# Rescheduling of the attention step lists: lead fractions, layer-0 P·V product placement, and work carried across the layer 0 to layer 1 boundary

A Trainium2 kernel in raw Bass, reviewed for correctness before it was run.

## The reference

~~~python
import numpy as np
import jax
import jax.numpy as jnp
def _softmax(x, axis=-1):
    return jax.nn.softmax(x, axis=axis)
def _gelu(x):
    return jax.nn.gelu(x, approximate=True)
def _silu(x):
    return jax.nn.silu(x)
def _sigmoid(x):
    return jax.nn.sigmoid(x)
def _layernorm(x, axis=-1, eps=1e-05):
    m = jnp.mean(x, axis=axis, keepdims=True)
    v = jnp.var(x, axis=axis, keepdims=True)
    return (x - m) / jnp.sqrt(v + eps)
def _scatter_add(tgt, idx, src, axis=0):
    return tgt.at[idx].add(src)
def _segment_sum(src, seg, n):
    return jax.ops.segment_sum(src, seg, n)
kernel_name = 'mk_seq_postln_d2_jaxref_r8_320b33'
def setup_inputs(seed: int=0):
    np.random.seed(seed)
    _w = jnp.asarray
    def _L0_attn_setup():
        import jax, jax.numpy as jnp
        import numpy as np
        D_MODEL, N_HEADS, N_KV, HEAD_DIM, D_LAT = (128, 8, 2, 128, 32)
        N_REP = N_HEADS // N_KV
        B, T = (2, 256)
        key = jax.random.key(seed)
        ks = jax.random.split(key, 8)
        s = lambda fan_in: 1.0 / np.sqrt(fan_in)
        return {'x': jax.random.normal(ks[0], (B, T, D_MODEL), jnp.float32), 'wq': jax.random.normal(ks[1], (D_MODEL, N_HEADS * HEAD_DIM), jnp.float32) * s(D_MODEL), 'wk_down': jax.random.normal(ks[2], (D_MODEL, N_KV * D_LAT), jnp.float32) * s(D_MODEL), 'wv_down': jax.random.normal(ks[3], (D_MODEL, N_KV * D_LAT), jnp.float32) * s(D_MODEL), 'wk_up': jax.random.normal(ks[4], (D_LAT, HEAD_DIM), jnp.float32) * s(D_LAT), 'wv_up': jax.random.normal(ks[5], (D_LAT, HEAD_DIM), jnp.float32) * s(D_LAT), 'wo': jax.random.normal(ks[6], (N_HEADS * HEAD_DIM, D_MODEL), jnp.float32) * s(N_HEADS * HEAD_DIM)}
    _L0_attn_in = _L0_attn_setup()
    def _L0_ffn_setup():
        import jax, jax.numpy as jnp
        import numpy as np
        BLOCK = 16
        _GRID = jnp.array([0.0, 0.5, 1.0, 1.5, 2.0, 3.0, 4.0, 6.0], dtype=jnp.float32)
        _MID = jnp.array([0.25, 0.75, 1.25, 1.75, 2.5, 3.5, 5.0], dtype=jnp.float32)
        def fp4_quant_dequant(x):
            shape = x.shape
            xb = x.reshape(shape[:-1] + (shape[-1] // BLOCK, BLOCK))
            scale = jnp.max(jnp.abs(xb), axis=-1, keepdims=True) / 6.0
            scale = jnp.maximum(scale, jnp.float32(1e-12))
            xn = xb / scale
            idx = jnp.searchsorted(_MID, jnp.abs(xn))
            q = _GRID[idx] * jnp.sign(xn) * scale
            return q.reshape(shape)
        def fp4_linear(x, w):
            xq = fp4_quant_dequant(x)
            wq = fp4_quant_dequant(w)
            return jnp.einsum('bsk,nk->bsn', xq, wq)
        key = jax.random.key(seed)
        k1, k2, k3, k4 = jax.random.split(key, 4)
        H, I = (128, 352)
        x = jax.random.normal(k1, (4, 512, H), dtype=jnp.float32)
        w_gate = jax.random.normal(k2, (I, H), dtype=jnp.float32) * 0.02
        w_up = jax.random.normal(k3, (I, H), dtype=jnp.float32) * 0.02
        w_down = jax.random.normal(k4, (H, I), dtype=jnp.float32) * 0.02
        return {'x': x, 'w_gate': w_gate, 'w_up': w_up, 'w_down': w_down}
    _L0_ffn_in = _L0_ffn_setup()
    def _L1_attn_setup():
        import jax, jax.numpy as jnp
        import numpy as np
        B, N, D = (2, 256, 128)
        H, G = (16, 4)
        HD = D // H
        key = jax.random.key(seed)
        ks = jax.random.split(key, 9)
        s = 0.02
        return {'x': jax.random.normal(ks[0], (B, N, D), dtype=jnp.float32), 'Wq': jax.random.normal(ks[1], (D, D), dtype=jnp.float32) * s, 'bq': jax.random.normal(ks[2], (D,), dtype=jnp.float32) * s, 'Wk': jax.random.normal(ks[3], (G * HD, D), dtype=jnp.float32) * s, 'bk': jax.random.normal(ks[4], (G * HD,), dtype=jnp.float32) * s, 'Wv': jax.random.normal(ks[5], (G * HD, D), dtype=jnp.float32) * s, 'bv': jax.random.normal(ks[6], (G * HD,), dtype=jnp.float32) * s, 'Wo': jax.random.normal(ks[7], (D, D), dtype=jnp.float32) * s, 'bo': jax.random.normal(ks[8], (D,), dtype=jnp.float32) * s}
    _L1_attn_in = _L1_attn_setup()
    def _L1_ffn_setup():
        import jax, jax.numpy as jnp
        import numpy as np
        THRESHOLD = 0.1
        key = jax.random.key(seed)
        k1, k2, k3 = jax.random.split(key, 3)
        B, S, D, E = (4, 512, 128, 8)
        inputs = jax.random.normal(k1, (B, S, D), dtype=jnp.float32)
        gate_w = jax.random.normal(k2, (D, E), dtype=jnp.float32) * 0.02
        gate_b = jnp.zeros((E,), dtype=jnp.float32)
        expert_w = jax.random.normal(k3, (E, D, D), dtype=jnp.float32) * 0.02
        expert_b = jnp.zeros((E, D), dtype=jnp.float32)
        return {'inputs': inputs, 'gate_w': gate_w, 'gate_b': gate_b, 'expert_w': expert_w, 'expert_b': expert_b}
    _L1_ffn_in = _L1_ffn_setup()
    _d = {'L0_attn_x': _L0_attn_in['x'], 'L0_attn_wq': _L0_attn_in['wq'], 'L0_attn_wk_down': _L0_attn_in['wk_down'], 'L0_attn_wv_down': _L0_attn_in['wv_down'], 'L0_attn_wk_up': _L0_attn_in['wk_up'], 'L0_attn_wv_up': _L0_attn_in['wv_up'], 'L0_attn_wo': _L0_attn_in['wo'], 'L0_ffn_w_gate': _L0_ffn_in['w_gate'], 'L0_ffn_w_up': _L0_ffn_in['w_up'], 'L0_ffn_w_down': _L0_ffn_in['w_down'], 'L1_attn_Wq': _L1_attn_in['Wq'], 'L1_attn_bq': _L1_attn_in['bq'], 'L1_attn_Wk': _L1_attn_in['Wk'], 'L1_attn_bk': _L1_attn_in['bk'], 'L1_attn_Wv': _L1_attn_in['Wv'], 'L1_attn_bv': _L1_attn_in['bv'], 'L1_attn_Wo': _L1_attn_in['Wo'], 'L1_attn_bo': _L1_attn_in['bo'], 'L1_ffn_gate_w': _L1_ffn_in['gate_w'], 'L1_ffn_gate_b': _L1_ffn_in['gate_b'], 'L1_ffn_expert_w': _L1_ffn_in['expert_w'], 'L1_ffn_expert_b': _L1_ffn_in['expert_b']}
    _x0 = _d['L0_attn_x']
    _d['L0_attn_x'] = jax.random.normal(jax.random.fold_in(jax.random.key(seed), 1), (1, 2048, 128), dtype=_x0.dtype)
    del _x0
    return _d
def reference(L0_attn_x, L0_attn_wq, L0_attn_wk_down, L0_attn_wv_down, L0_attn_wk_up, L0_attn_wv_up, L0_attn_wo, L0_ffn_w_gate, L0_ffn_w_up, L0_ffn_w_down, L1_attn_Wq, L1_attn_bq, L1_attn_Wk, L1_attn_bk, L1_attn_Wv, L1_attn_bv, L1_attn_Wo, L1_attn_bo, L1_ffn_gate_w, L1_ffn_gate_b, L1_ffn_expert_w, L1_ffn_expert_b):
    def _L0_attn_ref(x, wq, wk_down, wv_down, wk_up, wv_up, wo):
        import jax, jax.numpy as jnp
        import numpy as np
        D_MODEL, N_HEADS, N_KV, HEAD_DIM, D_LAT = (128, 8, 2, 128, 32)
        N_REP = N_HEADS // N_KV
        B, T = (2, 256)
        Bq, Tq, _ = x.shape
        scale = HEAD_DIM ** (-0.5)
        q = (x @ wq).reshape(Bq, Tq, N_KV, N_REP, HEAD_DIM)
        k_lat = (x @ wk_down).reshape(Bq, Tq, N_KV, D_LAT)
        v_lat = (x @ wv_down).reshape(Bq, Tq, N_KV, D_LAT)
        k = jnp.einsum('bkhl,ld->bkhd', k_lat, wk_up)
        v = jnp.einsum('bkhl,ld->bkhd', v_lat, wv_up)
        scores = jnp.einsum('bqhrd,bkhd->bhrqk', q, k) * scale
        causal = jnp.tril(jnp.ones((Tq, Tq), dtype=bool))
        scores = jnp.where(causal, scores, jnp.finfo(scores.dtype).min)
        probs = jax.nn.softmax(scores, axis=-1)
        y = jnp.einsum('bhrqk,bkhd->bqhrd', probs, v)
        y = y.reshape(Bq, Tq, N_HEADS * HEAD_DIM)
        return y @ wo
    def _L0_ffn_ref(x, w_gate, w_up, w_down):
        import jax, jax.numpy as jnp
        import numpy as np
        BLOCK = 16
        _GRID = jnp.array([0.0, 0.5, 1.0, 1.5, 2.0, 3.0, 4.0, 6.0], dtype=jnp.float32)
        _MID = jnp.array([0.25, 0.75, 1.25, 1.75, 2.5, 3.5, 5.0], dtype=jnp.float32)
        def fp4_quant_dequant(x):
            shape = x.shape
            xb = x.reshape(shape[:-1] + (shape[-1] // BLOCK, BLOCK))
            scale = jnp.max(jnp.abs(xb), axis=-1, keepdims=True) / 6.0
            scale = jnp.maximum(scale, jnp.float32(1e-12))
            xn = xb / scale
            idx = jnp.searchsorted(_MID, jnp.abs(xn))
            q = _GRID[idx] * jnp.sign(xn) * scale
            return q.reshape(shape)
        def fp4_linear(x, w):
            xq = fp4_quant_dequant(x)
            wq = fp4_quant_dequant(w)
            return jnp.einsum('bsk,nk->bsn', xq, wq)
        gate = fp4_linear(x, w_gate)
        y = fp4_linear(x, w_up)
        h = jax.nn.silu(gate) * y
        return fp4_linear(h, w_down)
    def _L1_attn_ref(x, Wq, bq, Wk, bk, Wv, bv, Wo, bo):
        import jax, jax.numpy as jnp
        import numpy as np
        B, N, D = (2, 256, 128)
        H, G = (16, 4)
        HD = D // H
        b, n, d = x.shape
        hpg = H // G
        q = (x @ Wq.T + bq).reshape(b, n, G, hpg, HD)
        k = (x @ Wk.T + bk).reshape(b, n, G, HD)
        v = (x @ Wv.T + bv).reshape(b, n, G, HD)
        scale = 1.0 / jnp.sqrt(jnp.float32(HD))
        scores = jnp.einsum('bqghd,bkgd->bghqk', q, k) * scale
        attn = jax.nn.softmax(scores, axis=-1)
        y = jnp.einsum('bghqk,bkgd->bqghd', attn, v).reshape(b, n, d)
        return y @ Wo.T + bo
    def _L1_ffn_ref(inputs, gate_w, gate_b, expert_w, expert_b):
        import jax, jax.numpy as jnp
        import numpy as np
        THRESHOLD = 0.1
        d = inputs.shape[-1]
        x = inputs.reshape(-1, d)
        gate_logits = jax.nn.softmax(x @ gate_w + gate_b, axis=-1)
        selected = (gate_logits >= THRESHOLD).astype(x.dtype)
        weights = gate_logits * selected
        wsum = jnp.sum(weights, axis=-1, keepdims=True)
        weights = weights / jnp.where(wsum == 0, jnp.ones_like(wsum), wsum)
        E = expert_w.shape[0]
        out = jnp.zeros((x.shape[0], expert_w.shape[-1]), dtype=x.dtype)
        for e in range(E):
            out = out + weights[:, e:e + 1] * (x @ expert_w[e] + expert_b[e])
        return out.reshape(*inputs.shape[:-1], out.shape[-1])
    x = L0_attn_x
    x = _layernorm(x + _L0_attn_ref(x, L0_attn_wq, L0_attn_wk_down, L0_attn_wv_down, L0_attn_wk_up, L0_attn_wv_up, L0_attn_wo), axis=-1)
    x = _layernorm(x + _L0_ffn_ref(x, L0_ffn_w_gate, L0_ffn_w_up, L0_ffn_w_down), axis=-1)
    x = _layernorm(x + _L1_attn_ref(x, L1_attn_Wq, L1_attn_bq, L1_attn_Wk, L1_attn_bk, L1_attn_Wv, L1_attn_bv, L1_attn_Wo, L1_attn_bo), axis=-1)
    x = _layernorm(x + _L1_ffn_ref(x, L1_ffn_gate_w, L1_ffn_gate_b, L1_ffn_expert_w, L1_ffn_expert_b), axis=-1)
    return x
_drawn_inputs = setup_inputs
def setup_inputs(seed=0):
    import zlib
    import numpy as np
    out = dict(_drawn_inputs(seed))
    spreads = {'L1_ffn_gate_b': (0.0, 0.344), 'L1_ffn_expert_b': (0.0, 0.1)}
    factors = {'L0_ffn_w_gate': 5.368,
     'L0_ffn_w_up': 5.131,
     'L0_ffn_w_down': 5.165,
     'L1_attn_Wq': 8.0,
     'L1_attn_bq': 8.0,
     'L1_attn_Wk': 8.0,
     'L1_attn_bk': 64.0,
     'L1_attn_Wv': 8.0,
     'L1_attn_bv': 8.0,
     'L1_attn_Wo': 8.0,
     'L1_attn_bo': 4.474}
    for name, (base, spread) in spreads.items():
        noise = np.random.default_rng([zlib.crc32(name.encode()), seed]).standard_normal(out[name].shape)
        drawn = base * np.exp(spread * noise) if base else spread * noise
        out[name] = jnp.asarray(drawn.astype(out[name].dtype))
    for name, factor in factors.items():
        out[name] = (out[name] * factor).astype(out[name].dtype)
    return out
~~~

## The kernel before

This version passed the check below.

Parts that the change does not touch are left out, as marked.

~~~python
import numpy as np
import concourse.bass as bass
from concourse import mybir
from contextlib import ExitStack
P = 128
T = 2048
D = 128
NT = T // P
QC = 512
NC = T // QC
QT = QC // P
HG = 4
LAT = 32
SHIFT = 3 * LAT
KR = SHIFT + 1
G0, G1 = 2, 4
HD0, HD1 = 128, 8
FF = 352
FB = 16
NE = 8
EPS = 1e-5
NEG = -1e30
VW0, VW1 = 64, 32
EXPONENT = 0x7f800000
NS = 4
NP_RING = 8
LEAD = 1 / 4
QUANT_STAGES = 11
CONST_W = 4 * P + 12
def constants():
    c = np.zeros((P, CONST_W), np.float32)
    i = np.arange(P)
    c[:, 0:P] = np.eye(P)
    c[:, P:2 * P] = np.where(i[:, None] > i[None, :], NEG, 0.0)
    c[:, 2 * P:3 * P] = np.where(i[None, :] > i[:, None], NEG, 0.0)
    for h in range(HG):
        c[:, 3 * P + h] = (i < SHIFT) & ((i % LAT) // HD1 == h)
    c[:, 3 * P + 4:3 * P + 8] = -0.5
    return c
def build(nc, A):
    f32, f32r, bf16, u32 = mybir.dt.float32, mybir.dt.float32r, mybir.dt.bfloat16, mybir.dt.uint32
    ACT, ALU, AX = mybir.ActivationFunctionType, mybir.AluOpType, mybir.AxisListType.X
    ctx = ExitStack()
    with ctx:
        def sb(name, shape, dt=f32):
            return ctx.enter_context(nc.sbuf_tensor(name, shape, dt))
        def flat(x):
            return x.rearrange("p q d -> p (q d)")
        def sem(name):
            return ctx.enter_context(nc.semaphore(name))
        const = sb("const", [P, CONST_W])
        ident, head_mask, minus_half = const[:, 0:P], const[:, 3 * P:3 * P + 4], const[:, 3 * P + 4:3 * P + 8]
        ident_b = sb("ident_b", [P, P], bf16)
        mask_kq = sb("mask_kq", [P, P], bf16)
        mask_qk = sb("mask_qk", [P, P], bf16)
        X = sb("X", [P, NT, D])
        XT = sb("XT", [P, T])
        KO0 = sb("KO0", [KR, G0, T], f32r)
        KO1 = sb("KO1", [KR, G1, T], f32r)
        QO = sb("QO", [KR, 3, HG, QC], f32r)
        QBUF = [QO[:, b, :, :] for b in range(3)] + [KO0[:, 0, :].rearrange("p (h q) -> p h q", h=HG)]
        QB = sb("QB", [SHIFT, QC], f32r)
        V0 = sb("V0", [P, NT, G0, VW0])
        V1 = sb("V1", [P, NT, G1, VW1])
        MP = sb("MP", [P, 4, HG, QT, NC])
        MS = sb("MS", [P, HG * QT])
        MR = sb("MR", [HG * QT, P], f32r)
        PR = sb("PR", [P, NP_RING, QC])
        OS = sb("OS", [P, 2, QC])
        OR = sb("OR", [P, QT, HG])
        ON = sb("ON", [P, QT, D])
        ONT = sb("ONT", [P, G0, QC])
        R = sb("R", [P, QT, D])
        ST = sb("ST", [P, QT, 6])
        MV = sb("MV", [P, QT, 2])
        VE = sb("VE", [P, QT])
        RS = sb("RS", [P, QT])
# ... lines 78 to 81 left out
        WQF = sb("WQF", [P, G0, P])
        WK3 = sb("WK3", [P, G0, SHIFT])
        WVO = sb("WVO", [P, G0, D])
# ... lines 85 to 87 left out
        WGT = sb("WGT", [P, FF])
        WUT = sb("WUT", [P, FF])
        WDT = sb("WDT", [P, 3, D])
        NQ = QT * FF
# ... lines 92 to 95 left out
        H = sb("H", [P, QT, FF])
        wq = flat(H[:, :, :])[:, 0:1024]
        wqT = qc[:, 0:1024].rearrange("p (h d) -> p h d", d=D)
        XQ = sb("XQ", [P, QT, D])
        XQT = sb("XQT", [P, QC])
        HQT = sb("HQT", [P, QT, 3, P])
# ... lines 102 to 105 left out
        WKV1T = sb("WKV1T", [P, 2 * LAT])
        WQ13 = sb("WQ13", [P, G1, SHIFT])
        WK13 = sb("WK13", [P, G1, SHIFT])
        bq3 = sb("bq3", [SHIFT, G1])
        bk3 = sb("bk3", [SHIFT, G1])
        bv_b = sb("bv_b", [P, LAT])
        bo_b = sb("bo_b", [P, D])
# ... lines 113 to 117 left out
        ACC, GWT = XQ, HQT[0:NE, :, 0, :]
        TMP = [x[:, 0:NE * D].rearrange("p (e d) -> p e d", e=NE) for x in (qa, qc)]
        OUT = sb("OUT", [P, QT, D])
        UNUSED = sb("UNUSED", [P, 1])
        GL = sb("GL", [P, QT, NE])
        GP = sb("GP", [P, QT, NE])
        G2 = sb("G2", [P, QT, NE])
        GM = sb("GM", [P, QT, 1])
        GS = sb("GS", [P, QT, 1])
        GW = sb("GW", [P, QT, NE])
        ps = ctx.enter_context(nc.psum_tensor("ps", [P, 8, QC], f32))
        OUT_BANKS = (4, 5)
        SCORE_BANKS = (2, 3)
# ... lines 131 to 149 left out
        summed = sem("summed")
        pool_chain = sem("pool_chain")
        tile_out = sem("tile_out")
        stored = sem("stored")
        consts_set = sem("consts_set")
        block = ctx.enter_context(nc.Block())
        def buffer_of(layer, it):
            return it % 3 if layer == 0 else it
        def queries(layer, c, g, it):
            return [("q1" if layer else "q0", g, c, buffer_of(layer, it))]
        def maxima(layer, c, g, it, chunks=None):
            top = c + 1 if layer == 0 else NC
            return [("max", layer, h, q, kc, c, g, buffer_of(layer, it)) for h in range(HG) for q in range(QT)
                    for kc in chunks or range(top)]
        def keys0(c):
            return [("xT", c)] + [("k0", g, c) for g in range(G0)] + [("v0", c)]
        def outs0(c, g):
            return [("out0", b, c, g) for b in range(2)]
        def gaps(text, steps):
            numbers = [int(n) for n in text.split()]
            assert len(numbers) == len(steps)
            return list(zip(numbers, steps))
        def quantised(name, *rest):
            return [(1, (name, *rest, stage)) for stage in range(QUANT_STAGES)]
        def attended0(c):
            return (gaps("4 3 4", [("on0", 1), ("y0", c), ("norm0", c)])
                    + quantised("quant_x", c, 0) + quantised("quant_x", c, 1)
                    + gaps("2 3 1 1 1 1 2 1 1 1", [("xq", c)] + [("gate", q) for q in range(QT)] + [("silu",)]
                           + [("up", q) for q in range(QT)]))
        def rest0(c):
            out = []
            for q in range(QT):
                h = quantised("quant_h", q)
                out += h[:3] + ([(0, ("hqT", q - 1))] if q else []) + h[3:]
            return out + gaps("3 3 4 2 3 1 1 1 1", [("hqT", QT - 1), ("down", c), ("norm1", c), ("x2T", c)]
                              + [("k1", g, c) for g in range(G1)] + [("v1", c)])
        def chunk1(c):
            return (gaps("4 2 4 3 2 3 3 1 1 1 1 0 2 2 0", [("on1", c), ("y1", c), ("norm2", c), ("x3T", c), ("logits", c),
                         ("gate_exp",), ("gate_w",), ("expert", 0, 0), ("expert", 0, 1), ("gwT", c), ("ebias", c),
                         ("sum", 0), ("expert", 1, 0), ("expert", 1, 1), ("sum", 1)])
                    + gaps("2 2 0 2 2 0 4 3", [("expert", 2, 0), ("expert", 2, 1), ("sum", 2), ("expert", 3, 0),
                                               ("expert", 3, 1), ("sum", 3), ("stats", c), ("final", c)]))
        fold = [("wqT", 0), ("wqT", 1), ("wupT",), ("fold_q",), ("fold_o",)]
        ffn_weights = (sum((quantised("quant_w", piece) for piece in range(5)), [])
                       + gaps("1 2 1 1", [("w1T",), ("wgT",), ("wuT",), ("wdT",)]))
        iters0 = [(c, g) for c in range(NC) for g in range(G0)]
        SCALE = (HD0 ** -0.5, HD1 ** -0.5)
        KO = (KO0, KO1)
        VO = (V0, V1)
        MADE = ("row_max", "quant_x", "quant_h", "norm1", "norm2", "gate_w")
        QUANTS = ("quant_x", "quant_h", "quant_w")
        BY_VECTOR = ("norm0", "quant_w", "stats", "final") + MADE
        BY_SCALAR = ("silu", "gate_exp")
        BANKLESS = BY_VECTOR + BY_SCALAR + ("sum",)
        ON_ACT = ("xT", "wqT", "wupT", "fold_q", "fold_o", "v0", "wgT", "wuT", "wdT", "w1T", "on0", "on1", "xq",
                  "gate", "hqT", "x2T", "x3T", "gwT", "shift")
        def key_tiles(layer, c):
            return (c + 1) * QT if layer == 0 else NT
        def first_query(layer, c, kt):
            return max(0, kt - c * QT) * P if layer == 0 else 0
        def interleave(behind, many):
            total = sum(gap for gap, _ in behind)
            scale = min(1, len(many) / total) if behind else 1
            out, taken, at = [], 0, 0
            for gap, step in behind:
                at += gap * scale
                out += many[taken:int(at)] + [step]
                taken = int(at)
            return out + many[taken:]
        def iteration(layer, c, g, beside, behind, urgent, carry, it):
            slots = key_tiles(layer, c) * HG
            early, late = beside[:HG - 1], interleave(behind, beside[HG - 1:])
            for slot in range(slots):
                yield ("scores", layer, c, g, it, slot // HG, slot % HG)
                if slot < HG - 1:
                    yield from early[slot:slot + 1]
                elif slot == HG - 1:
                    yield from carry + urgent
                else:
                    n, m = len(late), slots - HG
                    yield from late[n * (slot - HG) // m:n * (slot - HG + 1) // m]
                    if slot % HG == HG - 1:
                        for h in range(HG):
                            yield ("products", layer, c, g, it, slot // HG - 1, h)
        def last_products(layer, c, g, it):
            return [("products", layer, c, g, it, key_tiles(layer, c) - 1, h) for h in range(HG)]
        def stream(part, with_queries=True):
            out, starts, at, before = [], [], 0, 0
            for entry in part:
                layer, c, g, it = entry[:4]
                todo = maxima(*entry)
                n = len(todo)
                asked = ((keys0(c) if layer == 0 and g == 0 else []) + queries(layer, c, g, it)) if with_queries else []
                lead = before * 2 / 3
                out += [(at - lead + 0.7 * lead * i / len(asked) - 0.1, s) for i, s in enumerate(asked)]
                out += [(at + i, s) for i, s in enumerate(todo)]
                if len(entry) == 4 or NC - 1 in entry[4]:
                    b = buffer_of(layer, it)
                    out += [(at + n - 0.5, ("row_max", layer, c, b)), (at + n + 2.5, ("shift", layer, c, b))]
                starts.append(at)
                at, before = at + n, n
            return sorted(out, key=lambda e: e[0]), starts, at
        def between(out, lo, hi):
            return [s for place, s in out if lo <= place < hi]
        def steps0():
            part = [(0, c, g, i) for i, (c, g) in enumerate(iters0)]
            work, starts, end = stream(part)
            cuts = [a + int((b - a) * LEAD) for a, b in zip(starts[1:], starts[2:] + [end])] + [end + HG, end + HG]
            before = between(work, -1, cuts[0])
            FFN_A, FFN_B = 2 * QUANT_STAGES, 4 * QUANT_STAGES
            yield from before[:1] + fold + before[1:5] + interleave(ffn_weights[:FFN_A], before[5:])
            carry, outs, behind = [], [], ffn_weights[FFN_A:FFN_B]
            cuts = cuts[:-1] + [end + HG]
            for i, (_, c, g, it) in enumerate(part):
                beside = between(work, cuts[i], cuts[i + 1]) if i < len(part) - 1 else []
                if i == len(part) - 1:
                    beside = queries(1, 0, 0, 0) + maxima(1, 0, 0, 0, range(NC - 2))
                yield from iteration(0, c, g, beside, behind, outs, carry, it)
                carry, outs = last_products(0, c, g, it), outs0(c, g)
                behind = attended0(c) if g == G0 - 1 else gaps("4", [("on0", 0)]) + (rest0(c - 1) if c else ffn_weights[FFN_B:])
            yield from carry + outs
            beside = queries(1, 0, 1, 1) + maxima(1, 0, 0, 0, [NC - 2]) + maxima(1, 0, 1, 1, range(NC - 1))
            yield from interleave(attended0(NC - 1) + rest0(NC - 1), beside)
            yield from between(stream([(1, 0, 0, 0, [NC - 1])], False)[0], -1, QC)
        def steps1(c, first, last):
            part = ([(1, c, g, g) for g in range(G1)] + ([] if last else [(1, c + 1, g, g) for g in range(2)]))
            n = len(maxima(*part[0]))
            if first:
                part = [(1, c, 1, 1, [NC - 1])] + part[2:]
                work, starts, end = stream(part)
                work = [e for e in work if e[1][:3] != ("q1", 1, c)]
                till = starts[4] + int(n * LEAD)
                cuts = [i * till // G1 for i in range(G1 + 1)]
                cuts[0] = -1
            else:
                work, starts, end = stream(part)
                cuts = [n * (g + 1) + int(n * LEAD) for g in range(G1 + 1)]
                cuts = [min(cut, end + HG) for cut in cuts]
            carry = [] if first else last_products(1, c, G1 - 1, G1 - 1)
            for g in range(G1):
                outs = [("out1", g - 1)] if g else [] if first else [("out1", G1 - 1)]
                behind = [] if g or first else chunk1(c - 1)
                yield from iteration(1, c, g, between(work, cuts[g], cuts[g + 1]), behind, outs, carry, g)
                carry = last_products(1, c, g, g)
            if last:
                yield from carry + [("out1", G1 - 1)] + interleave(chunk1(c), [])
        def padded(steps):
            steps = list(steps)
            n = sum(is_side(s) for s in steps)
            return steps + [("pad",)] * (-n % NS)
        def is_side(step):
            return step[0] not in ("scores", "products") + BANKLESS
        def name_of(item):
            kind = item[0]
            if kind in ("k0", "k1", "on0", "out0", "hqT", "wqT"):
                return item[:2]
            return (kind, item[3]) if kind == "q0" else (kind,)
        def needs(step):
            kind = step[0]
            if kind == "max":
                _, layer, h, q, kc, c, g, b = step
                return [("q0", b), ("k0", g)] if layer == 0 else [("k1", g)]
            return {"fold_q": [("wqT", 0), ("wqT", 1), ("wupT",)], "fold_o": [("wupT",)],
                    "k0": [("xT",)], "v0": [("xT",)], "q0": [("xT",), ("fold_q",)],
                    "on0": [("out0", 0), ("out0", 1)], "on1": [("out1",)],
                    "y0": [("on0", 0), ("on0", 1), ("fold_o",)], "y1": [("on1",), ("w1T",)],
                    "gate": [("xq",), ("wgT",)], "up": [("wuT",)], "down": [("hqT", q) for q in range(QT)] + [("wdT",)],
                    "k1": [("x2T",), ("w1T",)], "v1": [("x2T",)], "q1": [("x2T",), ("w1T",)],
                    "logits": [("x3T",)], "ebias": [("gwT",)]}.get(kind, [])
        def is_made(step):
            return step[0] in MADE and not (step[0] in QUANTS and step[-1] < QUANT_STAGES - 1)
        def made_for(item):
            kind = item[0]
            return {"shift": ("row_max",), "xq": ("quant_x",), "hqT": ("quant_h", item[-1]), "x2T": ("norm1",), "x3T": ("norm2",),
                    "gwT": ("gate_w",)}.get(kind)
        def name_of_made(step):
            return step[:2] if step[0] == "quant_h" else step[:1]
        def is_zero(value):
            return isinstance(value, int) and value == 0
        class Count:
            def __init__(self, steps):
                kinds = [s[0] for s in steps]
# ... lines 332 to 337 left out
                self.logits = kinds.count("logits")
                self.outs = sum(k in ("out0", "out1") for k in kinds)
                self.groups = kinds.count("q0") + kinds.count("q1")
                self.bases = kinds.count("q1")
                self.shifts = kinds.count("shift")
                self.iterations = sum(s[0] == "scores" and s[5:] == (0, 0) for s in steps)
                self.tiles = kinds.count("sum")
                self.chunks = kinds.count("final")
            def plus(self, other, times=1):
# ... lines 347 to 353 left out
                new.logits = self.logits + other.logits * times
                new.outs = self.outs + other.outs * times
                new.groups = self.groups + other.groups * times
                new.bases = self.bases + other.bases * times
# ... lines 358 to 362 left out
        part0 = padded(steps0())
        first1 = padded(steps1(0, True, False))
        n0 = Count(part0)
        n1 = n0.plus(Count(first1))
        loop_steps = Count(padded(steps1(1, False, False)))
        def start_of(c):
            return n1.plus(loop_steps, c - 1)
        def parts(engine, walk):
            walk(part0, Count([]), 0)
            walk(first1, n0, 0)
            with engine.Fori(1, NC - 1) as c:
                walk(padded(steps1(c, False, False)), start_of(c), HG)
            walk(padded(steps1(NC - 1, False, True)), start_of(NC - 1), HG)
        @block.sync
        def _(sp):
# ... lines 378 to 392 left out
            for r in range(3):
                sp.dma_start(bq3[r * LAT:(r + 1) * LAT, :],
                             A["L1_attn_bq"].rearrange("(g r) -> r g", g=G1), allow_slow_non_contiguous=True).then_inc(ld["attn1"], 16)
                for j in range(HG):
                    sp.dma_start(bk3[r * LAT + j * HD1:r * LAT + (j + 1) * HD1, :],
                                 A["L1_attn_bk"].rearrange("(g r) -> r g", g=G1), allow_slow_non_contiguous=True).then_inc(ld["attn1"], 16)
            for dst, name, n in ((bv_b, "L1_attn_bv", LAT), (bo_b, "L1_attn_bo", D)):
                sp.dma_start(dst[:, :], A[name].rearrange("(a n) -> a n", a=1).broadcast_to([P, n])).then_inc(ld["attn1"], 16)
# ... lines 401 to 405 left out
            def walk(steps, n, lag):
                k, chunks = 0, 0
                for step in steps:
# ... lines 409 to 412 left out
                    elif step[0] == "final":
                        chunks += 1
                        sp.wait_ge(tile_out, n.chunks + chunks)
                        c = step[1]
                        to = out_v[:, c * QT:(c + 1) * QT, :] if isinstance(c, int) else out_v[:, bass.ds(c * QT, QT), :]
                        sp.dma_start(to, OUT[:, :, :]).then_inc(stored, 16)
                    k += is_side(step)
            parts(sp, walk)
            sp.wait_ge(stored, 16 * (NC + 1))
        N_ATTN1 = 16 * (4 + 3 * (1 + HG) + 2)
        @block.tensor
        def _(pe):
            def side_item(item, n, k):
# ... lines 426 to 449 left out
                elif kind in ("k0", "k1"):
                    g, c = item[1:]
                    w = WK3 if kind == "k0" else WK13
                    last = nc.tensor.matmul(bank[0:SHIFT, :], w[:, g, :], XT[:, c * QC:(c + 1) * QC],
                                            start=True, stop=True)
                elif kind == "v0":
# ... lines 456 to 477 left out
                elif kind == "q0":
                    g, c, _ = item[1:]
                    last = nc.tensor.matmul(bank[:, :], WQF[:, g, :], XT[:, c * QC:(c + 1) * QC],
                                            start=True, stop=True)
                elif kind == "q1":
                    g, c, _ = item[1:]
                    src = XT[:, c * QC:(c + 1) * QC] if isinstance(c, int) else XT[:, bass.ds(c * QC, QC)]
                    last = nc.tensor.matmul(bank[0:SHIFT, :], WQ13[:, g, :], src, start=True, stop=True)
                elif kind == "max":
                    layer, h, q, kc, c, g, par = item[1:]
                    n = (q + 1) * P if layer == 0 and kc == c else QC
                    causal = layer == 0 and kc == c
                    last = nc.tensor.matmul(bank[:, 0:n], QBUF[par][0:SHIFT, h, q * P:(q + 1) * P],
                                            KO[layer][0:SHIFT, g, kc * QC:kc * QC + n], start=True, stop=not causal)
                    if causal:
                        last = nc.tensor.matmul(bank[:, n - P:n], ident_b[:, :], mask_qk[:, :], start=False, stop=True)
                elif kind == "shift":
                    last = nc.tensor.transpose(bank[0:HG * QT, 0:P], MS[:, :], ident)
# ... lines 496 to 556 left out
            def scores(step, n, u):
                _, layer, c, g, it, kt, h = step
                nb = SCORE_BANKS[layer]
                q0 = first_query(layer, c, kt)
                causal = layer == 0 and kt >= c * QT
                pe.wait_ge(exp_done, n.units + 4 + max(0, u + 1 - nb))
                dst = ps[:, 8 - nb + u % nb, :]
                m = nc.tensor.matmul(dst[:, q0:QC], KO[layer][:, g, kt * P:(kt + 1) * P], QBUF[buffer_of(layer, it)][:, h, q0:QC],
                                     start=True, stop=not causal)
                if causal:
                    m = nc.tensor.matmul(dst[:, q0:q0 + P], ident_b[:, :], mask_kq[:, :], start=False, stop=True)
                m.then_inc(score_full, 1)
            def products(step, n, u, outs):
                _, layer, c, g, it, kt, h = step
                q0 = first_query(layer, c, kt)
                if kt == 0 and h == 0 and not (layer == 0 and it == 0):
                    pe.wait_ge(out_free, n.outs + outs)
                pe.wait_ge(exp_done, n.units + u + 5)
                if layer == 0:
                    dst = ps[(h % 2) * VW0:(h % 2 + 1) * VW0, OUT_BANKS[h // 2], q0:QC]
                else:
                    dst = ps[h * VW1:(h + 1) * VW1, OUT_BANKS[0], q0:QC]
                nc.tensor.matmul(dst, VO[layer][:, kt, g, :], PR[:, u % NP_RING, q0:QC],
                                 start=kt == 0, stop=kt == key_tiles(layer, c) - 1).then_inc(pv_done, 1)
            q_at = {}
            def walk(steps, n, lag):
                k, u, p, made_here, outs, groups, its = 0, 0, -lag, 0, 0, 0, 0
                at, made_at = {}, {}
                if not is_zero(n.side):
                    for j in range(NS):
                        pe.wait_ge(side_free[j], n.side // NS + 1)
                for step in steps:
# ... lines 589 to 594 left out
                    if kind == "products":
                        products(step, n, p, outs)
                        p += 1
                        continue
                    for name in needs(step):
                        if name in at:
                            j = at[name]
                            pe.wait_ge(side_free[j % NS], n.side // NS + j // NS + 2)
                            if kind == "max":
                                del at[name]
                    if kind == "scores":
                        if step[5:] == (0, 0):
                            if is_zero(n.units) and its == 0:
                                pe.wait_ge(ones_set, 1)
                            its += 1
# ... lines 610 to 615 left out
                    if kind in ("out0", "out1"):
                        outs += 1
                        pe.wait_ge(out_free, n.outs + outs)
                    if kind in ("q0", "q1"):
                        groups += 1
                        q_at[step[3]] = n.groups + groups
                    if kind == "max" and step[7] in q_at:
                        pe.wait_ge(q_ready, q_at.pop(step[7]))
                    if step == ("wqT", 0):
# ... lines 625 to 639 left out
        def _(act):
            def copy(out, in_):
                return nc.scalar.activation(out, in_, ACT.Copy)
            def side_item(item, n, k, lag):
# ... lines 644 to 649 left out
                if kind in ("out0", "out1"):
                    b = OUT_BANKS[item[1]] if kind == "out0" else OUT_BANKS[0]
                    if kind == "out1" or item[1] == 0:
                        act.wait_ge(pv_done, n.units + NP_RING - lag + pv_at[0])
                    copy(OS[:, item[1] % 2, :], ps[:, b, :]).then_inc(out_free, 1)
                if kind in ("q0", "k0", "k1"):
                    full()
                    if kind != "q0":
                        dst = KO[kind == "k1"][0:SHIFT, item[1], item[2] * QC:(item[2] + 1) * QC]
                    if kind == "q0":
                        for h in range(HG):
# ... lines 661 to 674 left out
                full()
                if kind == "xT" or kind == "x2T":
                    i = copy(XT[:, item[1] * QC:(item[1] + 1) * QC], bank)
                elif kind == "wqT":
                    i = copy(wqT[:, 4 * item[1]:4 * item[1] + 4, :], tiles)
# ... lines 680 to 695 left out
                elif kind == "w1T":
                    act.wait_ge(ld["attn1"], N_ATTN1)
                    copy(WO1T[:, :], bank[:, P:2 * P])
                    copy(WKV1T[:, :], bank[:, 2 * P:2 * P + 2 * LAT])
                    for g in range(G1):
                        for r in range(3):
                            copy(WQ13[:, g, r * LAT:(r + 1) * LAT], bank[:, g * LAT:(g + 1) * LAT])
# ... lines 703 to 724 left out
            def walk(steps, n, lag):
                k, u, logits = 0, 0, 0
                pv_at[0] = shifts_at[0] = heads_at[0] = 0
                for step in steps:
                    kind = step[0]
                    if kind == "scores":
                        _, layer, c, g, it, kt, h = step
                        q0 = first_query(layer, c, kt)
                        nb = SCORE_BANKS[layer]
                        act.wait_ge(score_full, n.units + u + 1)
                        act.wait_ge(pv_done, n.units + u + 1)
                        nc.scalar.activation(PR[:, u % NP_RING, q0:QC], ps[:, 8 - nb + u % nb, q0:QC], ACT.Exp,
                                             scale=SCALE[layer]).then_inc(exp_done, 1)
                        u += 1
# ... lines 739 to 759 left out
        def _(pool):
# ... lines 761 to 778 left out
            def masked(n, par):
                pool.wait_ge(q_base, n)
                nc.gpsimd.tensor_tensor(QBUF[par][0:SHIFT, 0, :], QB[:, :].bitcast(f32),
                                        head_mask[0:SHIFT, 0:1].broadcast_to([SHIFT, QC]), ALU.mult)
                for h in range(1, HG):
                    m = nc.gpsimd.tensor_scalar(QBUF[par][0:SHIFT, h, :], QB[:, :].bitcast(f32), head_mask[0:SHIFT, h:h + 1],
# ... lines 785 to 794 left out
            def walk(steps, n, lag):
                k, rs, bases, tiles = 0, 0, 0, 0
                for step in steps:
                    kind = step[0]
                    if kind in ("y0", "y1", "down", "stats"):
                        rs += 1
                        rstd(n.rstd + rs)
                    if kind == "q1":
                        bases += 1
                        masked(n.bases + bases, step[3])
# ... lines 805 to 815 left out
        def _(dve):
            v = nc.vector
            S = {"links": 0}
# ... lines 819 to 822 left out
            def quantise(stage, out, src, rows, width, end):
                nb = width // FB
                s, a, t = src, qa[0:rows, 0:width], qc[0:rows, 0:width]
                sc, rc = qs[0:rows, 0:nb], qr[0:rows, 0:nb]
                blk = lambda x: x.rearrange("p (n b) -> p n b", b=FB)
                bc = lambda x: x.unsqueeze(2).broadcast_to([rows, nb, FB])
                if S["links"]:
                    dve.wait_ge(chain, S["links"])
                if stage == 0:
                    i = v.tensor_reduce(sc, blk(s), AX, ALU.max, apply_absolute_value=True)
                elif stage == 1:
                    i = v.tensor_scalar(sc, sc, 1.0 / 6.0, 1e-12, ALU.mult, ALU.max)
                elif stage == 2:
                    i = v.reciprocal(rc, sc)
# ... lines 837 to 842 left out
                elif stage == 6:
                    i = v.tensor_scalar(t, t, 1.0, 0.75 * 2 ** 23, ALU.max, ALU.mult)
                elif stage == 7:
                    i = v.tensor_tensor(a, a, t, ALU.add)
                elif stage == 8:
                    i = v.tensor_tensor(a, a, t, ALU.subtract)
                elif stage == 9:
                    i = v.tensor_tensor(blk(out), blk(a), bc(sc), ALU.mult)
                if stage < QUANT_STAGES - 1:
                    S["links"] += 1
                    i.then_inc(chain, 1)
# ... lines 854 to 874 left out
            def chunk_of(c):
                return X[:, c * QT:(c + 1) * QT, :] if isinstance(c, int) else X[:, bass.ds(c * QT, QT), :]
            def gate_weights(acts):
                bc = lambda x: x.broadcast_to([P, QT, NE])
                dve.wait_ge(act_out, acts)
                link(v.tensor_reduce(GS[:, :, :], GP[:, :, :], AX, ALU.add))
# ... lines 881 to 887 left out
            def side_item(item, n, k, cnt):
# ... lines 889 to 901 left out
                elif kind in ("k0", "k1"):
                    tails(KO[kind == "k1"][0:SHIFT, item[1], item[2] * QC:(item[2] + 1) * QC], 1, bank,
                          bk3[:, item[1]:item[1] + 1] if kind == "k1" else None).then_inc(free, 1)
                elif kind == "q1":
                    g = item[1]
                    if cnt.groups > 1 or not is_zero(n.groups):
                        dve.wait_ge(q_ready, n.groups + cnt.groups - 1)
                    link(v.tensor_scalar(QB[:, :], bank[0:SHIFT, :], bq3[:, g:g + 1], None, ALU.add))
# ... lines 910 to 912 left out
                elif kind == "v1":
                    for g in range(G1):
                        i = v.tensor_tensor(V1[:, item[1] * QT:(item[1] + 1) * QT, g, 0:HD1],
                                            bank[:, 0:P].rearrange("p (t g l) -> p t g l", t=QT, g=G1)[:, :, g, :],
                                            bv_b[:, g * HD1:(g + 1) * HD1].unsqueeze(1).broadcast_to([P, QT, HD1]), ALU.add)
                    i.then_inc(free, 1)
                elif kind == "max":
                    _, layer, h, q, kc, c, g, par = item
                    w = (q + 1) * P if layer == 0 and kc == c else QC
                    v.tensor_reduce(MP[:, par, h, q, kc:kc + 1], bank[:, 0:w], AX, ALU.max).then_inc(free, 1)
                elif kind == "up":
                    q = item[1]
# ... lines 925 to 931 left out
            def chunk_item(item, bank, tiles, free, n, cnt):
# ... lines 933 to 956 left out
                elif kind == "logits":
                    bc = lambda x: x.broadcast_to([P, QT, NE])
                    link(v.tensor_tensor(GL[:, :, :], bank[:, 0:QT * NE].rearrange("p (q e) -> p q e", e=NE),
                                         gb_b[:, :].unsqueeze(1).broadcast_to([P, QT, NE]), ALU.add))
                    v.engine_nop().then_inc(free, 1)
                    link(v.tensor_reduce(GM[:, :, :], GL[:, :, :], AX, ALU.max))
                    v.tensor_tensor(GL[:, :, :], GL[:, :, :], bc(GM[:, :, :]), ALU.subtract).then_inc(logits_ready, 1)
                elif kind == "ebias":
# ... lines 965 to 972 left out
            def quantise_weights(piece, stage):
                if piece == 0 and stage == 0:
                    dve.wait_ge(ld["ffn0"], 16 * 5)
                if piece == 4 and stage == 0:
                    dve.wait_ge(ld["attn1"], N_ATTN1)
                    dve.wait_ge(ld["moe"], 64)
# ... lines 979 to 987 left out
            def bankless(step, n, cnt):
                kind = step[0]
                rstd = n.rstd + cnt.rstd
                if kind == "row_max":
                    _, layer, c, b = step
                    top = c + 1 if layer == 0 else NC
                    v.tensor_reduce(MS[:, :], MP[:, b, :, :, 0:top].rearrange("p h q k -> p (h q) k"), AX, ALU.max,
                                    negate=True).then_inc(made, 1)
                elif kind == "norm0":
# ... lines 997 to 1020 left out
            def walk(steps, n, lag):
# ... lines 1022 to 1026 left out
                for step in steps:
# ... lines 1028 to 1030 left out
                    if kind in ("q0", "k0", "k1"):
                        cnt.heads += 1
                    if kind in ("q0", "q1"):
                        cnt.groups += 1
                    if kind in BY_SCALAR:
# ... lines 1036 to 1040 left out
                    mine = kind not in ON_ACT
                    if kind in QUANTS and step[-1] > 0:
                        bankless(step, n, cnt)
                        continue
                    if mine and own is not None and not (kind == "max" and own_kind == "max"):
                        dve.wait_ge(side_free[own % NS], n.side // NS + own // NS + 2)
                        own = None
# ... lines 1048 to 1071 left out
_INS = ['L0_attn_x', 'L0_attn_wq', 'L0_attn_wk_down', 'L0_attn_wv_down', 'L0_attn_wk_up', 'L0_attn_wv_up',
# ... lines 1073 to 1075 left out
def kernel(**inputs):
    import concourse.bacc as bacc
    from concourse.bass_utils import run_bass_kernel_spmd
    nc = bacc.Bacc("TRN2", target_bir_lowering=False, num_devices=1)
    arrays = {name: np.ascontiguousarray(inputs[name]) for name in _INS}
    arrays["consts"] = constants()
    A = {name: nc.dram_tensor("in_" + name, a.shape, mybir.dt.from_np(a.dtype), kind="ExternalInput").ap()
         for name, a in arrays.items()}
    A["out"] = nc.dram_tensor("result", (1, T, D), mybir.dt.float32, kind="ExternalOutput").ap()
# ... lines 1085 to 1088 left out
~~~

## The change

The change shortens stalls on the tensor engine without changing any arithmetic. The row-maximum work runs further ahead of the scores (lead 5/16 instead of 1/4). The layer-0 products are issued in pairs that sit side by side in one PSUM bank, after every second score. At the layer boundary, part of the first quantisation of `H` is pulled forward within the last layer-0 iteration. Eight maxima of layer-1 group 1 now run at the end of part 0, so that they cover the shift DMA of group 0.

~~~diff
--- before.py
+++ after.py
@@ -23,9 +23,10 @@
 VW0, VW1 = 64, 32
 EXPONENT = 0x7f800000
 NS = 4
 NP_RING = 8
-LEAD = 1 / 4
+LEAD = 5 / 16
+LEAD1 = 5 / 16
 QUANT_STAGES = 11
 CONST_W = 4 * P + 12
 def constants():
     c = np.zeros((P, CONST_W), np.float32)
@@ -191,8 +192,9 @@
                                                ("expert", 3, 1), ("sum", 3), ("stats", c), ("final", c)]))
         fold = [("wqT", 0), ("wqT", 1), ("wupT",), ("fold_q",), ("fold_o",)]
         ffn_weights = (sum((quantised("quant_w", piece) for piece in range(5)), [])
                        + gaps("1 2 1 1", [("w1T",), ("wgT",), ("wuT",), ("wdT",)]))
+        SIDE_BY_SIDE = (P // VW0, P // VW1)
         iters0 = [(c, g) for c in range(NC) for g in range(G0)]
         SCALE = (HD0 ** -0.5, HD1 ** -0.5)
         KO = (KO0, KO1)
         VO = (V0, V1)
@@ -215,11 +217,11 @@
                 at += gap * scale
                 out += many[taken:int(at)] + [step]
                 taken = int(at)
             return out + many[taken:]
-        def iteration(layer, c, g, beside, behind, urgent, carry, it):
+        def iteration(layer, c, g, beside, behind, urgent, carry, it, begun=[]):
             slots = key_tiles(layer, c) * HG
-            early, late = beside[:HG - 1], interleave(behind, beside[HG - 1:])
+            early, late = beside[:HG - 1], begun + interleave(behind, beside[HG - 1:])
             for slot in range(slots):
                 yield ("scores", layer, c, g, it, slot // HG, slot % HG)
                 if slot < HG - 1:
                     yield from early[slot:slot + 1]
@@ -227,10 +229,10 @@
                     yield from carry + urgent
                 else:
                     n, m = len(late), slots - HG
                     yield from late[n * (slot - HG) // m:n * (slot - HG + 1) // m]
-                    if slot % HG == HG - 1:
-                        for h in range(HG):
+                    if (slot + 1) % SIDE_BY_SIDE[layer] == 0:
+                        for h in range(slot % HG + 1 - SIDE_BY_SIDE[layer], slot % HG + 1):
                             yield ("products", layer, c, g, it, slot // HG - 1, h)
         def last_products(layer, c, g, it):
             return [("products", layer, c, g, it, key_tiles(layer, c) - 1, h) for h in range(HG)]
         def stream(part, with_queries=True):
@@ -248,8 +250,9 @@
                     out += [(at + n - 0.5, ("row_max", layer, c, b)), (at + n + 2.5, ("shift", layer, c, b))]
                 starts.append(at)
                 at, before = at + n, n
             return sorted(out, key=lambda e: e[0]), starts, at
+        BEGUN = 8
         def between(out, lo, hi):
             return [s for place, s in out if lo <= place < hi]
         def steps0():
             part = [(0, c, g, i) for i, (c, g) in enumerate(iters0)]
@@ -257,34 +260,39 @@
             cuts = [a + int((b - a) * LEAD) for a, b in zip(starts[1:], starts[2:] + [end])] + [end + HG, end + HG]
             before = between(work, -1, cuts[0])
             FFN_A, FFN_B = 2 * QUANT_STAGES, 4 * QUANT_STAGES
             yield from before[:1] + fold + before[1:5] + interleave(ffn_weights[:FFN_A], before[5:])
-            carry, outs, behind = [], [], ffn_weights[FFN_A:FFN_B]
+            carry, outs, behind, begun = [], [], ffn_weights[FFN_A:FFN_B], []
             cuts = cuts[:-1] + [end + HG]
             for i, (_, c, g, it) in enumerate(part):
                 beside = between(work, cuts[i], cuts[i + 1]) if i < len(part) - 1 else []
                 if i == len(part) - 1:
-                    beside = queries(1, 0, 0, 0) + maxima(1, 0, 0, 0, range(NC - 2))
-                yield from iteration(0, c, g, beside, behind, outs, carry, it)
+                    begun = [step for _, step in behind[1:QUANT_STAGES]]
+                    beside = queries(1, 0, 0, 0) + begun[:HG - 2] + maxima(1, 0, 0, 0, range(NC - 2))
+                    begun, behind = begun[HG - 2:], behind[:1] + behind[QUANT_STAGES:]
+                yield from iteration(0, c, g, beside, behind, outs, carry, it, begun)
                 carry, outs = last_products(0, c, g, it), outs0(c, g)
                 behind = attended0(c) if g == G0 - 1 else gaps("4", [("on0", 0)]) + (rest0(c - 1) if c else ffn_weights[FFN_B:])
             yield from carry + outs
             beside = queries(1, 0, 1, 1) + maxima(1, 0, 0, 0, [NC - 2]) + maxima(1, 0, 1, 1, range(NC - 1))
             yield from interleave(attended0(NC - 1) + rest0(NC - 1), beside)
-            yield from between(stream([(1, 0, 0, 0, [NC - 1])], False)[0], -1, QC)
+            work, starts, _ = stream([(1, 0, 0, 0, [NC - 1]), (1, 0, 1, 1, [NC - 1])], False)
+            yield from between(work, -1, starts[1] + BEGUN)
         def steps1(c, first, last):
             part = ([(1, c, g, g) for g in range(G1)] + ([] if last else [(1, c + 1, g, g) for g in range(2)]))
             n = len(maxima(*part[0]))
             if first:
                 part = [(1, c, 1, 1, [NC - 1])] + part[2:]
                 work, starts, end = stream(part)
-                work = [e for e in work if e[1][:3] != ("q1", 1, c)]
-                till = starts[4] + int(n * LEAD)
+                work = [(max(place, BEGUN), s) for place, s in work
+                        if s[:3] != ("q1", 1, c) and (place >= BEGUN or s[0] == "q1")]
+                work.sort(key=lambda e: e[0])
+                till = starts[4] + int(n * LEAD1)
                 cuts = [i * till // G1 for i in range(G1 + 1)]
-                cuts[0] = -1
+                cuts[0] = BEGUN
             else:
                 work, starts, end = stream(part)
-                cuts = [n * (g + 1) + int(n * LEAD) for g in range(G1 + 1)]
+                cuts = [n * (g + 1) + int(n * LEAD1) for g in range(G1 + 1)]
                 cuts = [min(cut, end + HG) for cut in cuts]
             carry = [] if first else last_products(1, c, G1 - 1, G1 - 1)
             for g in range(G1):
                 outs = [("out1", g - 1)] if g else [] if first else [("out1", G1 - 1)]
~~~

## The check

The check is the build for the chip, then a run in the instruction-level simulator with its race detector on. The run must end, and the outputs must be finite and agree with the reference within bounds. The ways it can end:

A. it passes
B. a data race: two accesses to the same memory (SBUF, PSUM or DRAM) that nothing orders, a PSUM bank conflict among them
C. a semaphore race: a wait that different increments can meet, or an increment or clear that is not ordered with a wait and can change what the wait sees
D. deadlock or hang: instructions wait on each other for ever, whether the build finds the cycle, the simulator stops, or the run times out
E. NaN or inf turns up in an output or on the way
F. wrong values: finite, but they differ from the reference by more than the check allows
G. a read of memory that was never written or still holds another tile's data, or an access out of bounds
H. the build refuses the kernel: no space, an operand or instruction that the hardware rules do not allow, or a check of the builder such as low-precision accumulation
I. the chip stops the program with an error

## The review, before the run

All engines walk one shared list. The risk is therefore a step placed before its producer, a buffer refilled too early, or a step lost or doubled at a cut.

**Layer-0 query buffers (`buffer_of` = `it % 3`).** This is the tightest numeric margin. `q0(it)` sits at `starts[it] - 2/3*before - 0.1`, one third of the way into the previous group, or later. It must fall in iteration `it-2`, once the scores of `it-3` are past.
- Group sizes are 16, 16, 32, 32, 48, 48, 64, 64, and the cuts become 21, 42, 74, 111, 159, 212, 276, 324.
- The first requests fall at 21.23, 42.57, 74.57, 111.9, 159.9 and 213.23, each just past its cut.
- 5/16 is below 1/3, so no buffer is refilled early. The PE `q0` matmul follows the old scores in order, and the copies wait for that matmul.

**Layer-0 shifts.** They sit at `starts[it+1]+2.5`. The smallest cut offset is 5, so each is still issued in iteration `it-1`. The last is at 322.5, below 324.

**Layer-1 cuts.** `first` ends at `starts[4]+20` = 228, where `starts[4]` = 208 is group (1,1,1,1). The loop's stream puts that group at 64 and its first cut at 84, again 64+20, so nothing is lost or repeated.
- The `q1` of group 2 is at 85.23, just above 84, so the loop still emits it.
- The loop cuts are 84, 148, 212, 276, 340. The `q1` places 149.2, 213.2 and 277.2 stay in the same iterations as before.
- In the last chunk, `min(cut, end + HG)` = 260 includes the shift at 258.5.

**`BEGUN` handover.** Part 0 takes places below 16+8 = 24, so group 1 contributes maxima 0..7. `first1` keeps `place >= BEGUN`, which gives 8..15, then `row_max` at 15.5 and the shift at 18.5.
- `q1` of group 2 moves from 5.23 to 8 and stays ahead of its maxima at 16. Buffer 2 was last read by iteration 5.
- `("k1", 1)` for chunk 3 precedes the extra maxima, which wait through `needs`. `q_at` for buffer 1 was popped earlier.
- `row_max` waits for the last `max` of `first1`. `MP` is indexed by buffer.
- `MS` is rewritten only after DVE has consumed later PE maxima, so the earlier transpose has finished.
- Side counts move by multiples of four here, and `padded` covers any other case.

**Products order.** For layer 0, slot 5 gives kt 0, heads 0 and 1. Slot 7 gives heads 2 and 3. Order within `p` is unchanged, so `PR[:, u % NP_RING` still matches. Layer 1 is identical to before.
- The score at (kt,1) already waited for exp of (kt-1,3), so the pair adds no wait.
- exp of unit u needs product u-8, which is always earlier in the list, across iteration boundaries too (carry at slot 3).
- Product kt=0, h=0 at slot 5 follows both `out0` steps of slot 3 and waits on `out_free`, so ACT has finished reading banks 4 and 5.
- Heads of one bank use partitions 0–63 and 64–127, hence different quadrants; `start` of one does not clear the other.

**Pulled-forward quantisation, the place that deserves least trust.** At i=7 `behind` is `on0`, then `rest0(2)`. `behind[1:11]` is stages 0..9 of `quant_h` 0, and stage 10 stays behind `on0`. The order is 0,1 | carry, out0 | 2..9 | two maxima, `on0`, 10.
- `H` was completed by `up` in iteration 6. `q1` waits for DVE's `own`, then stage 0 waits for `q1`.
- `out0` now falls between stages 1 and 2. The visible names give it `OS`, `OR` and `ON`, not `qa`, `qc`, `qs` or `qr`.
- If its hidden DVE code uses `link`, `S["links"]` should count that too, and stage 2 waits for the total.
- Only stage 10 counts as made, so `hqT` still waits for the right step.

Numerics, shapes and written regions are unchanged. What remains is the hidden helper code.

Chances: A 0.84, B 0.05, C 0.02, D 0.04, E 0.01, F 0.02, G 0.01, H 0.01, I 0.00.

Forecast: A

## The result

The version passed the check.

## An earlier try

An earlier version of this change gave wrong values:

~~~text
output 0 (1, 2048, 128): relative error 3.644e-01 (under 2e-2 is asked for); farthest at (0, 75, 71): 1.7467809915542603 for -1.609371304512024
~~~

From that version to this one:

~~~diff
--- before.py
+++ after.py
@@ -18,19 +18,19 @@
 FF = 352
 FB = 16
 NE = 8
 EPS = 1e-5
 NEG = -1e30
 VW0, VW1 = 64, 32
 EXPONENT = 0x7f800000
 NS = 4
 NP_RING = 8
-LEAD = 1 / 4
+LEAD = 5 / 16
 LEAD1 = 5 / 16
 QUANT_STAGES = 11
 CONST_W = 4 * P + 12
 def constants():
     c = np.zeros((P, CONST_W), np.float32)
     i = np.arange(P)
     c[:, 0:P] = np.eye(P)
     c[:, P:2 * P] = np.where(i[:, None] > i[None, :], NEG, 0.0)
     c[:, 2 * P:3 * P] = np.where(i[None, :] > i[:, None], NEG, 0.0)
@@ -277,19 +277,21 @@
             yield from interleave(attended0(NC - 1) + rest0(NC - 1), beside)
             work, starts, _ = stream([(1, 0, 0, 0, [NC - 1]), (1, 0, 1, 1, [NC - 1])], False)
             yield from between(work, -1, starts[1] + BEGUN)
         def steps1(c, first, last):
             part = ([(1, c, g, g) for g in range(G1)] + ([] if last else [(1, c + 1, g, g) for g in range(2)]))
             n = len(maxima(*part[0]))
             if first:
                 part = [(1, c, 1, 1, [NC - 1])] + part[2:]
                 work, starts, end = stream(part)
-                work = [e for e in work if e[1][:3] != ("q1", 1, c)]
+                work = [(max(place, BEGUN), s) for place, s in work
+                        if s[:3] != ("q1", 1, c) and (place >= BEGUN or s[0] == "q1")]
+                work.sort(key=lambda e: e[0])
                 till = starts[4] + int(n * LEAD1)
                 cuts = [i * till // G1 for i in range(G1 + 1)]
                 cuts[0] = BEGUN
             else:
                 work, starts, end = stream(part)
                 cuts = [n * (g + 1) + int(n * LEAD1) for g in range(G1 + 1)]
                 cuts = [min(cut, end + HG) for cut in cuts]
             carry = [] if first else last_products(1, c, G1 - 1, G1 - 1)
             for g in range(G1):
~~~

## Which parts matter

Each of these was run through the same check:

- the change without its part at lines 231 to 232 (from `if slot % HG == HG - 1:`) of the kernel before: passed the check

## Why

The change alters no arithmetic. It reorders one step list that every engine walks, so the first things to check are that each step still occurs exactly once, after its producer and before its buffer is reused. The most fragile place is the hand-over from part 0 to `first1`, and the earlier try shows it.

**Hand-over at `BEGUN`.** Part 0 takes `between(work, -1, starts[1] + BEGUN)`, that is places below 16 + 8 = 24. This covers group 0's last 16 maxima, its `row_max` at 15.5, its `shift` at 18.5, and maxima 0..7 of group 1. `first1` starts at `cuts[0] = BEGUN` and runs maxima 8..15.

In the stream of `first1`, group 2 starts at 16 and `before` is 16. Its query step therefore sits at 16 − 10.67 − 0.1 = 5.23, below 8. Part 0's stream holds only groups 0 and 1, and no queries, so part 0 does not emit it either.

The earlier try only filtered out `("q1", 1, c)` and then cut at 8, so `("q1", 2, 0, 2)` was in neither list. The passing version keeps it with `or s[0] == "q1"` and moves it with `max(place, BEGUN)`. The stable sort leaves it ahead of the maximum at 8 and well before its own maxima at 16.

**Why that slip was silent.** `Count` takes `groups` and `bases` from the same lists, so the semaphore totals still agreed on all engines. `needs` for a layer-1 `max` asks only for `("k1", g)`. The other guard, `if kind == "max" and step[7] in q_at`, finds no entry for buffer 2, because layer 0's iteration 5 (5 % 3 = 2) had already used its own.

Group 2 of chunk 0 then read that iteration's layer-0 queries. Its `row_max` and `shift` came from the same stale queries, which fits a finite but wrong output. The farthest error, at token 75, lies in chunk 0.

**Layer-0 queries and `LEAD`.** `q0` of an odd iteration sits one third into the previous group, less 0.1: 42.57, 111.9 and 213.23. The cuts at 5/16 are 42, 111 and 212, so each falls in iteration `it - 2`, after the scores of `it - 3` that share its buffer. With 3/8 the cut at 111 would become 114, and `q0` of iteration 5 would be listed before iteration 2's last score, which still reads buffer 2 (not run).

**Layer-1 cuts.** `till` is 208 + 20 = 228, and the loop's first cut is 64 + 20 = 84 in its own stream. Both mark the same point, 20 places into group (c+1, 1), because both use `LEAD1`. Two different fractions there would lose or repeat steps (not run).

**Products.** For layer 0, slot 5 issues heads 0 and 1 of the previous key tile and slot 7 issues heads 2 and 3. The order by `p` is unchanged, so `PR[:, u % NP_RING` still matches. The score at slot 5 already waits for four exps, so the pair adds no later wait. For layer 1 the expression gives `range(0, 4)`, as before. The version without this part also passed, so either placement passes the check.

**Pulled-forward quantisation.** `behind[1:QUANT_STAGES]` is ten steps, stages 0..9 of `quant_h` 0. Two are placed after `q1` and eight lead `late`. `behind[:1] + behind[QUANT_STAGES:]` keeps `on0` and stage 10, so nothing is lost. The `up` steps that fill `H` for chunk 2 belong to `attended0(2)`, which runs in iteration 6.

**Not settled.** The step from the earlier try also raised `LEAD` from 1/4 to 5/16, and the two edits were not run apart. The base kernel passed with 1/4, and the dropped query follows from the code, so `LEAD` is an unlikely cause. Only the products part was run left out. The code of `up`, and any DVE code for `out0` between stages 1 and 2, are not printed.

## On a chip

The pass shows neither a run on the chip nor any time saved by the new schedule; nothing shown bears on that. For the paired products, the Trainium skill's PSUM page reports measurements that accumulation bits are cleared per bank and quadrant, so two heads on partitions 0–63 and 64–127 of one bank should stay independent on hardware too.

## The review in hindsight

The forecast was right. The deciding step was the hand-over arithmetic: "`q1` of group 2 moves from 5.23 to 8 and stays ahead of its maxima at 16." That is the exact step the earlier try dropped. The match of `till` = 228 with the loop's cut at 84 and the 5/16 against 1/3 margin also hold.

One real flaw is the ranking. The review named the pulled-forward quantisation as least trusted and gave B 0.05 against F 0.02. A layer-1 `q1` lost at this cut meets no visible guard: `needs` for a layer-1 `max` lists only `("k1", g)`, and `q_at` skips a buffer without an entry. Those two printed places show how such a slip escapes a hang, and the earlier try ended in finite wrong values.

## What to carry to other kernels

When a schedule is cut into lists by position, compute the position of every step near each cut and confirm that it lands in exactly one list, including steps placed ahead of their group such as buffer fills. When all engines count from the same list, a dropped producer can leave the semaphore totals consistent, so it can appear as wrong values with no hang. Check separately that a consumer's wait is tied to its own producer and is not skipped when no record of it exists.
